# A change to a kernel

A Trainium2 kernel in raw Bass. Each change is traced through the code before it is run; then its result is given, and at the end why.

## The inputs

The reference program's inputs, by name, type and shape:

~~~text
x: float32 [6250, 256]
src: int32 [206250]
dst: int32 [206250]
L0_gnn_W1: float32 [256, 256]
L0_gnn_b1: float32 [256]
L0_gnn_W2: float32 [256, 256]
L0_gnn_b2: float32 [256]
L0_mix_W_qkv: float32 [256, 768]
L0_mix_b_qkv: float32 [768]
L0_mix_W_out: float32 [256, 256]
L0_mix_b_out: float32 [256]
L0_ffn_W_fx: float32 [256, 512]
L0_ffn_b_fx: float32 [512]
L0_ffn_W_x: float32 [256, 512]
L0_ffn_b_x: float32 [512]
L0_ffn_W_slice: float32 [64, 64]
L0_ffn_b_slice: float32 [64]
L0_ffn_W_q: float32 [64, 64]
L0_ffn_W_k: float32 [64, 64]
L0_ffn_W_v: float32 [64, 64]
L0_ffn_W_out: float32 [512, 256]
L0_ffn_b_out: float32 [256]
L0_ffn_temperature: float32 [1, 8, 1, 1]
~~~

## The kernel

This version passes the check below. Parts that the changes do not touch are left out, as marked.

~~~python
from contextlib import ExitStack
import concourse.bass as bass
from concourse import mybir
ALU = mybir.AluOpType
ACT = mybir.ActivationFunctionType
F32 = mybir.dt.float32
F16 = mybir.dt.float16
BF16 = mybir.dt.bfloat16
I32 = mybir.dt.int32
AX = mybir.AxisListType
RMAX = bass.bass_isa.ReduceOp.max
P = 128
def divisor(n):
    return max(d for d in range(1, P + 1) if n % d == 0)
def reached(t, least):
    return not isinstance(t, int) or t >= least
def within(t, end):
    return not isinstance(t, int) or t < end
def pipeline(body, tiles, unroll, lead=0, lag=0):
    for t in range(-lead, tiles + lag):
        body(t, t % unroll, t // unroll)
def gps_layer(nc, x, src, dst, W1, b1, W2, b2, W_qkv, b_qkv, W_mo, b_mo,
              W_fx, b_fx, W_x, b_x, W_sl, b_sl, W_q, W_k, W_v, W_fo, b_fo, temp, out):
    N, C = x.shape
    E = src.shape[0]
    NT = P
    T = -(-N // NT)
    LAST = N - (T - 1) * NT
    NODES = T * NT
    WIN = 2
# ... lines 31 to 41 left out
    UW = 4
    UNITS = WPT // UW
    ROWL = divisor(E)
# ... lines 45 to 47 left out
    HEADS, D = 8, W_sl.shape[0]
    HG = HEADS * D
    CB = C // P
    HB = HG // P
    SH = 2048.0
    assert C == 256 and CB == 2 and D == 64 and HG == 512 and G * GW * SUPER == NODES and T % 2 == 1
    assert UW * KC <= 512 and E > SCAP and LAST > 96 and WPT == BATCHES_T * BW == UNITS * UW
    def rows(t):
        return LAST if isinstance(t, int) and t == T - 1 else NT
# ... lines 57 to 63 stand in the diff
        def sb(name, shape, dt=F32):
            return life.enter_context(nc.sbuf_tensor(name, shape, dt))
        def sem(name):
            return life.enter_context(nc.semaphore(name))
        def carve(region):
            at = [0]
            def take(shape, dt=F32):
                n = 1
                for s in shape[1:]:
                    n *= s
                words = n if dt in (F32, I32) else -(-n // 2)
                a = region[0:shape[0], at[0]:at[0] + words]
                at[0] += words
                assert at[0] <= region.shape[1], (at[0], region.shape)
                if dt != F32:
                    a = a.bitcast(dt)
                if dt == F16 and n % 2:
                    a = a[:, 0:n]
                if len(shape) == 3:
                    a = a.rearrange("p (a b) -> p a b", b=shape[2])
                if len(shape) == 4:
                    a = a.rearrange("p (a b c) -> p a b c", b=shape[2], c=shape[3])
                return a
# ... lines 87 to 92 left out
        ident = sb("ident", [P, P])
# ... lines 94 to 102 left out
        small = sb("small", [P, 24])
# ... lines 104 to 110 left out
        ones_row = sb("ones_row", [2, P])[:, :]
        peak = sb("peak", [2, 4])[:, :]
        ps = life.enter_context(nc.psum_tensor("ps", [P, 8, 512], F32))
        at_f32 = at[:, :, :].rearrange("p a b -> p (a b)").bitcast(F32)
# ... lines 115 to 120 left out
        EXPONENT = 0x7F800000
        take = carve(at_f32)
# ... lines 123 to 135 left out
        with ExitStack() as stage:
# ... lines 137 to 194 left out
            wprod, wprod_used, dve_step = sem("wprod"), sem("wprod_used"), sem("dve_step")
# ... lines 196 to 235 left out
            def _(pool):
                nc.gpsimd.memset(ident[:, :], 0.0).then_inc(ident_sem, 1)
# ... lines 238 to 269 left out
            def _(dve):
                steps = [0]
                def step(ins):
                    steps[0] += 1
                    ins.then_inc(dve_step, 1)
                    dve.wait_ge(dve_step, steps[0])
# ... lines 276 to 291 left out
                v.tensor_copy(ident16[:, :], ident[:, :]).then_inc(ident_sem, 1)
# ... lines 293 to 318 left out
                for g in range(G):
                    last = v.tensor_scalar(junk[:, g % 2, 0:ROWL], rowd[:, g, :], wfirst[:, g:g + 1], 0.0,
# ... lines 321 to 338 left out
                for g in range(G):
                    v.tensor_scalar(dl[:, g, :], dstg[:, g, :], wfirst[:, g:g + 1], None, ALU.subtract).then_inc(dl_ready, 1)
# ... lines 341 to 350 left out
                v.tensor_tensor(deg, cut[:, :, 1:], cut[:, :, 0:SUPER], ALU.subtract).then_inc(deg_made, 1)
# ... lines 352 to 359 left out
                v.tensor_reduce(small[0:GW, 0:1], some.rearrange("p g w -> p (g w)"), AX.X, ALU.add).then_inc(deg_ready, 1)
# ... lines 361 to 369 left out
            def _(pe):
# ... lines 371 to 410 left out
                t.transpose(ps[0:NT, 5, 0:T], degr, ident[0:T, 0:T]).then_inc(deg_turned, 1)
                pe.wait_ge(deg_ready, 1)
                t.matmul(ps[0:1, 0, 0:1], lhsT=small[0:GW, 0:1], rhs=ones[0:GW, 0:1], start=True, stop=True).then_inc(deg_turned, 1)
            @block.scalar
            def _(act):
                a = nc.scalar
                act.wait_ge(wt_turned, 1)
                a.copy(wvT.rearrange("p a b c -> p (a b c)"), ps[:, 1, :]).then_inc(wt_stored, 1)
                act.wait_ge(wt_turned, 2)
                a.copy(wxT.rearrange("p a b c -> p (a b c)"), ps[:, 2:4, :].rearrange("p a b -> p (a b)")).then_inc(wt_stored, 1)
                act.wait_ge(wprod, 1)
                a.copy(wvo.rearrange("p a b -> p (a b)"), ps[:, 4, :]).then_inc(wprod_used, 1)
# ... lines 423 to 430 left out
        def shifted_slot(b, u, n, ring):
            return (b + n) % ring, u + (b + n) // ring
        def count_degrees():
            with ExitStack() as stage:
# ... lines 435 to 462 left out
                def _(dve):
                    v = nc.vector
                    dve.wait_ge(g_iotas, 1)
                    def hots(r):
# ... lines 467 to 469 left out
                        v.tensor_scalar(tile_id, ids_f, 1.0 / NT, 0.5 / NT - 0.5, ALU.mult, ALU.add).then_inc(g_step, 1)
# ... lines 471 to 502 left out
        with ExitStack() as stage:
# ... lines 504 to 547 left out
            ln_step, hi_ready, fq_step, zeroed = sem("ln_step"), sem("hi_ready"), sem("fq_step"), sem("zeroed")
# ... lines 549 to 571 left out
            def _(dve):
                v = nc.vector
                v.memset(xn[:, :, C:C + 2], 1.0).then_inc(zeroed, 1)
                dve.wait_ge(zeroed, 1)
# ... lines 576 to 579 left out
                v.tensor_scalar(dun[:, :], dinv[:, :], 1.0 / SH, None, ALU.mult).then_inc(dinv_ready, 1)
                dve.wait_ge(dinv_ready, 2)
                def edge_keys(g):
# ... lines 583 to 587 left out
                    v.tensor_scalar(src_lo[:, r], srcg[:, g], P - 1, None, ALU.bitwise_and).then_inc(parts_made, 1)
# ... lines 589 to 593 left out
                    v.scalar_tensor_tensor(out=second[:, g], in0=beyond, scalar=1024.0, in1=second[:, g],
                                           op0=ALU.mult, op1=ALU.add).then_inc(parts_made, 1)
# ... lines 596 to 654 left out
            def _(pe):
                te = nc.tensor
# ... lines 657 to 735 left out
            def _(act):
# ... lines 737 to 755 left out
                def norms(t, b):
# ... lines 757 to 763 left out
                    a.activation(k4[0:rows(t), b, :], qk2[0:rows(t), b, C:2 * C], ACT.Square, scale=rqk[0:rows(t), b, 1:2]).then_inc(k4_ready, 1)
                def turned(t, b, u):
                    act.wait_ge(q2_turned, t + 1)
                    if reached(t, RING):
                        act.wait_ge(q_out[b], 16 * u)
                    a.copy(q2t_now[:, b].rearrange("p a b -> p (a b)"),
                           ps[:, 6 + b % 2, 0:CB * NT]).then_inc(q2T_stored, 1)
                a.activation(dinv[:, :], degT[:, :], ACT.Sqrt, bias=ones[:, 0:1]).then_inc(deg_root, 1)
                def low_keys(g):
# ... lines 773 to 775 left out
                    a.copy(keyl[:, g % 2], src_lo[:, g % 2]).then_inc(keyl_ready, 1)
# ... lines 777 to 805 left out
        def sum_edges(layer, halves, scratch, un):
# ... lines 807 to 825 left out
            with ExitStack() as stage:
# ... lines 827 to 849 left out
                def _(act):
                    with act.Fori(0, ROWS) as r:
                        act.wait_ge(e_dst_ids, 16 * r + 16 + 16 * rows_before)
                        nc.scalar.copy(dst_f, dst_ids).then_inc(e_dst, 1)
# ... lines 854 to 867 left out
                def _(dve):
# ... lines 869 to 871 left out
                    v.memset(small[:, 0:1], 0.0).then_inc(e_added, 1)
# ... lines 873 to 893 left out
            with ExitStack() as stage:
# ... lines 895 to 897 left out
                def _(pool):
                    pool.wait_ge(e_scale, s0 + 1)
                    nc.gpsimd.partition_all_reduce(small[:, 3:4], small[:, 2:3], P, RMAX).then_inc(e_scale, 1)
                @block.scalar
                def _(act):
                    act.wait_ge(e_scale, s0 + 5)
                    nc.scalar.activation(halves[0:NT, :, 0:C], acc[0:NT], ACT.Identity,
                                         scale=small[0:NT, 7:8]).then_inc(e_scale, 1)
                @block.vector
                def _(dve):
                    v = nc.vector
                    v.tensor_reduce(small[0:NT, 2:3], acc[0:NT].rearrange("p t c -> p (t c)"), AX.X, ALU.max,
                                    apply_absolute_value=True).then_inc(e_scale, 1)
                    dve.wait_ge(e_scale, s0 + 2)
                    v.tensor_scalar(small[:, 4:5], small[:, 3:4], 1e-30, None, ALU.max).then_inc(e_scale, 1)
                    dve.wait_ge(e_scale, s0 + 3)
                    v.tensor_scalar(small[:, 5:6].bitcast(I32), small[:, 4:5].bitcast(I32), EXPONENT, None, ALU.bitwise_and)
                    v.tensor_scalar(small[:, 6:7].bitcast(I32), small[:, 4:5].bitcast(I32), EXPONENT, EXPONENT,
                                    ALU.bitwise_and, ALU.bitwise_xor).then_inc(e_scale, 1)
                    dve.wait_ge(e_scale, s0 + 4)
                    v.tensor_scalar(small[:, 7:8], small[:, 6:7], 2.0 ** 13, None, ALU.mult)
                    v.tensor_scalar(small[:, 8:9], small[:, 5:6], 2.0 ** -14, None, ALU.mult).then_inc(e_scale, 1)
# ... lines 920 to 929 left out
        with ExitStack() as stage:
# ... lines 931 to 940 left out
            peaks, peak_row = ps[0:2, 4, 384:512], ps[:, 4, 380:382]
# ... lines 942 to 952 left out
            summed, low_ready, agg_ready = sem("summed"), sem("low_ready"), sem("agg_ready")
# ... lines 954 to 957 left out
            def _(pool):
                g = nc.gpsimd
                def self_loops(t, b):
                    last = (UNITS - 1) * UW * WIN
# ... lines 962 to 965 left out
                def lower(t, b):
                    pool.wait_ge(z_ready, t + 1)
                    g.tensor_tensor(hs2[0:NT, bass.ds(t, 1), C:2 * C].rearrange("p t c -> p (t c)"), zs[0:NT, b, :],
                                    hs2[0:NT, bass.ds(t, 1), 0:C].rearrange("p t c -> p (t c)"),
                                    ALU.subtract).then_inc(low_made, 1)
# ... lines 971 to 977 left out
            def _(dve):
                v = nc.vector
                def column_norms():
# ... lines 981 to 985 left out
                    v.tensor_scalar(rn, rn, float(N) ** -0.5, None, ALU.mult).then_inc(rn_step, 1)
                def weights_of_q2():
                    dve.wait_ge(mkv_product, 1)
                    for c in range(CB):
                        v.scalar_tensor_tensor(out=mp[:, c, :], in0=bvw_kept, scalar=kx[:, c, C:C + 1],
                                               in1=ps[:, 3, c * C:(c + 1) * C], op0=ALU.mult, op1=ALU.add).then_inc(m_kept, 1)
# ... lines 992 to 995 left out
                def widest():
                    v.tensor_reduce(small[:, 13:14], b1b[:, :], AX.X, ALU.max, apply_absolute_value=True)
                    v.tensor_reduce(small[:, 9:10], wlog_f, AX.X, ALU.max, apply_absolute_value=True).then_inc(scale_step, 1)
                def widest_of_all():
                    dve.wait_ge(scale_step, 3)
                    v.tensor_reduce(peak[:, 0:1], peaks, AX.X, ALU.max).then_inc(scale_step, 1)
                    dve.wait_ge(scale_step, 4)
                    v.tensor_scalar(peak[:, 2:4], ident[0:2, 0:2], peak[:, 0:1], None, ALU.mult).then_inc(scale_step, 1)
                def scales():
# ... lines 1005 to 1010 left out
                    v.tensor_scalar(small[:, 18:20].bitcast(I32), small[:, 14:16].bitcast(I32), EXPONENT, EXPONENT,
                                    ALU.bitwise_and, ALU.bitwise_xor).then_inc(scale_step, 1)
                    dve.wait_ge(scale_step, 10)
                    v.tensor_scalar(small[:, 20:22], small[:, 16:18], 2.0 ** -14, None, ALU.mult)
                    v.tensor_scalar(small[:, 22:24], small[:, 18:20], 2.0 ** 13, None, ALU.mult).then_inc(scale_step, 1)
# ... lines 1016 to 1018 left out
                    v.tensor_scalar(wscaled, wlog_f, small[:, 22:23], None, ALU.mult).then_inc(scale_step, 1)
# ... lines 1020 to 1025 left out
                def hots(t, i):
# ... lines 1027 to 1029 left out
                    for keys, iota, hot, width in ((key_hi, iota_hi, hot_hi, KC), (key_lo, iota_lo, hot_lo, P)):
                        last = v.tensor_tensor(hot[:, s, :].rearrange("p (q k r) -> p q k r", k=width, r=2),
# ... lines 1032 to 1034 left out
                    last.then_inc(hot_ready, 1)
# ... lines 1036 to 1040 left out
                def bias(t, b):
# ... lines 1042 to 1044 left out
                    v.scalar_tensor_tensor(out=zb[0:NT, b, :], in0=ps[0:NT, 5, b * C:(b + 1) * C],
                                           scalar=dun[0:NT, bass.ds(t, 1)], in1=b1b[0:NT, :],
                                           op0=ALU.mult, op1=ALU.add).then_inc(zb_ready, 1)
                def tile(t, b, u):
                    for i in range(BATCHES_T):
# ... lines 1050 to 1063 left out
                        if t == 1 and i == 0:
                            dve.wait_ge(scale_step, 6)
                            v.tensor_copy(small[:, 11:13], peak_row).then_inc(scale_step, 1)
# ... lines 1067 to 1073 left out
            def _(pe):
                te = nc.tensor
# ... lines 1076 to 1099 left out
                def turn_peaks():
                    pe.wait_ge(scale_step, 2)
                    te.transpose(peaks, small[:, 9:11], ident[:, :]).then_inc(scale_step, 1)
                def spread_peaks():
                    pe.wait_ge(scale_step, 5)
                    te.matmul(peak_row, lhsT=ones_row, rhs=peak[:, 2:4], start=True, stop=True).then_inc(scale_step, 1)
                def aggregate(t, b, ks):
                    for k in ks:
# ... lines 1108 to 1117 left out
                        if k == T - 1:
                            mm.then_inc(summed, 1)
# ... lines 1120 to 1155 left out
            def _(act):
                a = nc.scalar
                def store(t, m, b, u):
                    act.wait_ge(built, t * WPT + (m + 1) * UW)
                    if m == 0 and reached(t, 2):
                        act.wait_ge(summed, t - 1)
# ... lines 1162 to 1166 left out
                def lows(t, b):
                    act.wait_ge(summed, t + 1)
                    if reached(t, 2):
                        act.wait_ge(agg_ready, t - 1)
                    a.copy(low[0:NT, b, :], ps[0:NT, 2 + b, C:2 * C]).then_inc(low_ready, 1)
                def keep(t, b):
# ... lines 1173 to 1175 left out
                    a.copy(aggT[:, b].rearrange("p a b -> p (a b)"), ps[:, 4, b * CB * NT:(b + 1) * CB * NT]).then_inc(aggT_ready, 1)
                def relu(t, b):
# ... lines 1178 to 1182 left out
                    for to in (zs[0:NT, b, :], hs2[0:NT, bass.ds(t, 1), 0:C].rearrange("p t c -> p (t c)")):
                        last = a.activation(to, zb[0:NT, b, :], ACT.Relu, scale=dsc[0:NT, bass.ds(t, 1)])
                    last.then_inc(z_ready, 1)
                def tile(t, b, u):
                    for m in range(UNITS):
                        if within(t, T - 1):
                            store(t + 1, m, *shifted_slot(b, u, 1, 2))
                        if t == -1 and m == 2:
                            act.wait_ge(kx_turned, 1)
                            a.copy(kxT.rearrange("p a b c -> p (a b c)"), ps[:, 2, :]).then_inc(kxT_kept, 1)
                            a.activation(rn, kx[:, :, C + 2], ACT.Sqrt).then_inc(rn_step, 1)
                        if t == 0 and m == 0:
                            a.activation(square, w1[:, :, :].rearrange("p a b -> p (a b)"), ACT.Square,
                                         accum_out=small[:, 10:11]).then_inc(scale_step, 1)
                        if t == 1 and m == 2:
                            act.wait_ge(scale_step, 7)
                            a.activation(small[:, 15:16], small[:, 12:13], ACT.Sqrt, scale=float(C * P)).then_inc(scale_step, 1)
# ... lines 1200 to 1216 left out
        take = carve(key_lo[:, :].bitcast(F32))
        sT = take([P, CB, HB, P])
        w_sum = take([P, HB])
        w_acc = take([P, HB, NT])
        take = carve(key_hi[:, :].bitcast(F32))
        w2 = take([P, CB, C])
        b2b = take([P, C])
        x1 = hs_f32.rearrange("p (t c) -> p t c", c=C)
        late_f = big_f[:, T * C:]
        FINAL_WORDS = CB * HG + HB * C + HG + 3 * P + C
        take = carve(late_f[:, T * C - FINAL_WORDS:])
        wfx = take([P, CB, HG])
        wfo = take([P, HB, C])
        bfx = take([P, HG])
        bdq = take([P, P])
        bdk = take([P, P])
# ... lines 1233 to 1239 stand in the diff
        kT = take([P, HB, P])
        vv = take([P, HB, P])
        sc = take([P, HB, D])
# ... lines 1243 to 1248 left out
        zeroed, loaded = sem("f_zeroed"), sem("f_loaded")
        WS = 2.0 ** 15
        with ExitStack() as stage:
# ... lines 1252 to 1257 left out
            xn2h = take([P, 2, C], F16)
            xn2l = take([P, 2, C], F16)
            xn2T = take([P, 2, 2, CB * NT], F16)
            lg = take([P, 2, HEADS, D])
            ew = take([P, 2, HEADS, D])
# ... lines 1263 to 1268 stand in the diff
            mv = take([P, 2, 2])
            rstd = take([P, 2])
            w2_loaded = sem("w2_loaded")
            at_loaded, base_loaded = [sem(f"l2_at_loaded{b}") for b in range(2)], [sem(f"l2_base_loaded{b}") for b in range(2)]
            w_out = [sem(f"w_out{b}") for b in range(2)]
            summed, aggT_ready, multiplied = sem("l2_summed"), sem("l2_aggT_ready"), sem("l2_multiplied")
            x1_ready, ln_step, xn2_ready = sem("x1_ready"), sem("l2_ln_step"), sem("xn2_ready")
            xn2_turned, xn2T_ready, logits_ready = sem("xn2_turned"), sem("xn2T_ready"), sem("logits_ready")
# ... lines 1277 to 1283 stand in the diff
            def _(sp):
                sp.dma_start(w2, W2.rearrange("(b p) n -> p b n", p=P)).then_inc(w2_loaded, 16)
                sp.dma_start(b2b, b2.rearrange("(a n) -> a n", a=1).to_broadcast([P, C])).then_inc(w2_loaded, 16)
                def tile(t, b, u):
                    if reached(t, 2):
                        sp.wait_ge(summed, t - 1)
# ... lines 1290 to 1295 left out
                pipeline(tile, T, 2)
            @block.tensor
            def _(pe):
                te = nc.tensor
                def sum_tile(t, b, u, k):
# ... lines 1301 to 1309 left out
                    if k == T - 1:
                        mm.then_inc(summed, 1)
# ... lines 1312 to 1317 left out
                def mix(t, b, u):
# ... lines 1319 to 1321 left out
                    for i, w in enumerate((wvo[:, 0, :], wvo[:, 1, :], mkv[:, 0, :], mkv[:, 1, :])):
                        mm = te.matmul(ps[:, 2, 0:C], lhsT=turned_in[:, b, i, :], rhs=w, start=(i == 0), stop=(i == 2 * CB - 1))
                    mm.then_inc(mixed, 1)
                def turn_x(t, b):
                    pe.wait_ge(xn2_ready, t + 1)
                    for h, x_half in enumerate((xn2h, xn2l)):
                        for c in range(CB):
                            n = h * CB + c
                            mm = te.matmul(ps[:, 3, n * NT:(n + 1) * NT], lhsT=x_half[0:NT, b, c * P:(c + 1) * P],
                                           rhs=ident16[0:NT, 0:NT], start=True, stop=True)
                    mm.then_inc(xn2_turned, 1)
                def logits(t, b):
                    pe.wait_ge(xn2T_ready, t + 1)
                    for c in range(CB):
                        for xh, wh in ((0, 0), (0, 1), (1, 0)):
                            mm = te.matmul(ps[0:NT, 4, :], lhsT=xn2T[:, b, xh, c * NT:(c + 1) * NT], rhs=wlog16[:, wh, c, :],
                                           start=(c == 0 and xh == wh == 0), stop=(c == CB - 1 and xh == 1))
                    mm.then_inc(logits_ready, 1)
# ... lines 1340 to 1346 stand in the diff
                                           rhs=ident16[0:rows(t), 0:rows(t)], start=(w_half is ewh), stop=(w_half is ewl))
                    mm.then_inc(w_turned, 1)
                    for c in range(CB):
                        for w_half, x_half in ((ewh, xn2h), (ewl, xn2h), (ewh, xn2l)):
                            mm = te.matmul(ps[:, 6 + c, :], lhsT=x_half[0:rows(t), b, c * P:(c + 1) * P],
                                           rhs=w_half[0:rows(t), b, :], start=False, stop=False, skip_group_check=True)
                    mm.then_inc(s_added, 1)
                def tile(t, b, u):
                    for k in range(T):
                        if reached(t, 0) and within(t, T):
                            sum_tile(t, b, u, k)
                        if reached(t, 1) and within(t, T + 1):
                            if k == 3:
                                mix(t - 1, *shifted_slot(b, u, -1, 2))
# ... lines 1361 to 1371 left out
            def _(dve):
                v = nc.vector
                def norm(t, b, u):
                    dve.wait_ge(multiplied, t + 1)
                    v.scalar_tensor_tensor(out=zb[0:NT, b, :], in0=ps[0:NT, 3, 0:C], scalar=dun2[0:NT, bass.ds(t, 1)],
                                           in1=b2b[0:NT, :], op0=ALU.mult, op1=ALU.add).then_inc(zb_ready, 1)
# ... lines 1378 to 1384 left out
                    v.bn_stats(st[0:NT, b, :], x1[0:NT, t, :]).then_inc(ln_step, 1)
# ... lines 1386 to 1393 left out
                    for x_part in (xn2, xn2h):
                        v.tensor_scalar(x_part[0:NT, b, :], x1[0:NT, t, :], mv[0:NT, b, 0:1], rstd[0:NT, b:b + 1],
                                        ALU.subtract, ALU.mult).then_inc(xn2_step, 1)
                    dve.wait_ge(xn2_step, 3 * t + 3)
                    v.tensor_tensor(xn2l[0:NT, b, :], xn2[0:NT, b, :], xn2h[0:NT, b, :], ALU.subtract).then_inc(xn2_ready, 1)
                def shift(t, b):
# ... lines 1400 to 1404 left out
                    v.tensor_reduce(hmax[0:NT, b, :], lg[0:NT, b], AX.X, ALU.max).then_inc(soft_step, 1)
                    dve.wait_ge(soft_step, 6 * t + 2)
                    v.tensor_tensor(lg[0:NT, b], lg[0:NT, b],
                                    hmax[0:NT, b, :].rearrange("p (h o) -> p h o", o=1).to_broadcast([NT, HEADS, D]),
                                    ALU.subtract).then_inc(shifted, 1)
                def divide(t, b):
                    dve.wait_ge(exp_ready, t + 1)
                    v.tensor_reduce(hsum[0:NT, b, :], ew[0:NT, b], AX.X, ALU.add).then_inc(soft_step, 1)
# ... lines 1413 to 1415 left out
                    v.scalar_tensor_tensor(out=ew[0:NT, b], in0=ew[0:NT, b], scalar=WS,
                                           in1=hsum[0:NT, b, :].rearrange("p (h o) -> p h o", o=1)
                                           .to_broadcast([NT, HEADS, D]), op0=ALU.mult, op1=ALU.mult).then_inc(soft_step, 1)
                def split(t, b):
                    dve.wait_ge(soft_step, 6 * t + 5)
                    ewf = ew[0:NT, b].rearrange("p h d -> p (h d)")
# ... lines 1422 to 1445 stand in the diff
                    a.copy(xn2T[:, b].rearrange("p a b -> p (a b)"), ps[:, 3, 0:2 * CB * NT]).then_inc(xn2T_ready, 1)
                    act.wait_ge(shifted, t + 1)
                    a.activation(ew[0:NT, b], lg[0:NT, b], ACT.Exp).then_inc(exp_ready, 1)
                def turned(t, b, u):
                    act.wait_ge(w_turned, t + 1)
                    if reached(t, 2):
# ... lines 1452 to 1466 stand in the diff
                    act.wait_ge(w_out[b], 16 * len(range(b, T, 2)))
# ... lines 1468 to 1475 stand in the diff
                               (wfo, W_fo.rearrange("(b p) n -> p b n", p=P)),
                               (bfx, b_fx.rearrange("(a n) -> a n", a=1).to_broadcast([P, HG])),
                               (bfb, b_fo.rearrange("(a n) -> a n", a=1).to_broadcast([P, C]))):
                    pool.dma_start(to, of).then_inc(loaded, 16)
                pool.wait_ge(zeroed, 1)
                for to, of in ((bdq, W_q), (bdk, W_k), (bdv, W_v)):
# ... lines 1482 to 1488 stand in the diff
                        g.tensor_tensor(base_in[:, b, :], base_in[:, b, :], bvo, ALU.add).then_inc(biased, 1)
# ... lines 1490 to 1496 stand in the diff
        with ExitStack() as stage:
            pe_step, dve_step, act_step = sem("f_pe_step"), sem("f_dve_step"), sem("f_act_step")
# ... lines 1499 to 1510 stand in the diff
                for t in range(T):
                    if t >= SLOTS:
                        sp.wait_ge(mixed, t - SLOTS + 1)
                    if t >= IN_SEMS:
                        sp.wait_ge(w_in[t % IN_SEMS], 16 * (t // IN_SEMS))
                    sp.dma_start(turned_rows[t % SLOTS], wT_dram[bass.ds(t, 1)].rearrange("t p n -> (t p) n")
                                 ).then_inc(w_in[t % IN_SEMS], 16)
            @block.gpsimd
            def _(pool):
# ... lines 1520 to 1526 stand in the diff
                pe.wait_ge(loaded, 160)
                for p in range(HB):
                    for i in range(CB):
                        mm = te.matmul(ps[:, 2, p * P:(p + 1) * P], lhsT=sT[:, i, p, :], rhs=wfx[:, i, p * P:(p + 1) * P],
                                       start=(i == 0), stop=(i == CB - 1))
                mm.then_inc(pe_step, 1)
                pe.wait_ge(dve_step, 1)
                for p in range(HB):
                    mm = te.transpose(ps[:, 3, p * P:(p + 1) * P], tok[:, p, :], ident[:, :])
                mm.then_inc(pe_step, 1)
                pe.wait_ge(act_step, 1)
                for p in range(HB):
                    te.matmul(ps[:, 4, p * P:(p + 1) * P], lhsT=bdq, rhs=tokT[:, p, :], start=True, stop=True)
                for p in range(HB):
                    te.matmul(ps[:, 5, p * P:(p + 1) * P], lhsT=bdk, rhs=tokT[:, p, :], start=True, stop=True)
                for p in range(HB):
                    mm = te.matmul(ps[:, 6, p * P:(p + 1) * P], lhsT=tokT[:, p, :], rhs=bdv, start=True, stop=True)
                mm.then_inc(pe_step, 1)
                pe.wait_ge(act_step, 2)
                pe.wait_ge(dve_step, 2)
# ... lines 1547 to 1556 stand in the diff
                mm.then_inc(pe_step, 1)
                pe.wait_ge(act_step, 5)
                for p in range(HB):
                    mm = te.matmul(ps[:, 2 + p // 2, (p % 2) * C:(p % 2 + 1) * C], lhsT=oT[:, p, :], rhs=wfo[:, p, :],
# ... lines 1561 to 1574 stand in the diff
                a = nc.scalar
                def flat(y):
                    return y.rearrange("p a b -> p (a b)")
                act.wait_ge(pe_step, 2)
                a.copy(flat(tokT), ps[:, 3, :]).then_inc(act_step, 1)
# ... lines 1580 to 1593 stand in the diff
                act.wait_ge(rows_out, 16 * T)
            @block.vector
            def _(dve):
                v = nc.vector
                own = sem("f_own")
                n = [0]
                def step(ins):
# ... lines 1601 to 1612 stand in the diff
                        v.scalar_tensor_tensor(out=tok[r, p, h * D:(h + 1) * D], in0=bfx[r, c], scalar=w_sum[r, p:p + 1],
                                               in1=ps[r, 2, c], op0=ALU.mult, op1=ALU.add).then_inc(own, 1)
                n[0] += 2 * HB
                dve.wait_ge(own, n[0])
                for p in range(HB):
                    last = v.tensor_scalar(tok[:, p, :], tok[:, p, :], wrec[:, p:p + 1], None, ALU.mult)
# ... lines 1619 to 1624 stand in the diff
                    s = ps[r, 7, :].rearrange("p (a b) -> p a b", b=P)[:, :, h * D:(h + 1) * D]
                    step(v.tensor_reduce(smax[r, :], s, AX.X, ALU.max))
                    last = v.tensor_tensor(sc[r], s, smax[r, :].rearrange("p (a o) -> p a o", o=1)
                                           .to_broadcast([D, HB, D]), ALU.subtract)
                last.then_inc(dve_step, 1)
                dve.wait_ge(act_step, 3)
                step(v.tensor_reduce(ssum, sc, AX.X, ALU.add))
                step(v.reciprocal(ssum, ssum))
                for h in range(2):
                    r = slice(h * D, (h + 1) * D)
# ... lines 1635 to 1646 stand in the diff
        'L0_ffn_temperature']
def kernel(**inputs):
    import numpy as _np
# ... lines 1650 to 1654 left out
    for name in _INS:
        a = _np.ascontiguousarray(inputs[name])
        arrays[f"in_{name}_dram"] = a
        args.append(nc.dram_tensor(f"in_{name}_dram", a.shape, _mybir.dt.from_np(a.dtype), kind="ExternalInput").ap())
    out = nc.dram_tensor("out_0_dram", inputs["x"].shape, _mybir.dt.float32, kind="ExternalOutput").ap()
# ... lines 1660 to 1662 left out
~~~

## The check

Each version is built for the chip and then run in the instruction-level simulator with its race detector on. The run must end, and the outputs must be finite and agree with the reference within bounds. A version can fail by a data race, a semaphore race, a deadlock, NaN or inf, wrong values, a read of memory that it has not written, or a refusal by the build. The simulator fills memory that was never written with NaN and refuses most reads of bytes that still belong to an earlier tile.

## Change 1, to the kernel above

~~~diff
--- before.py
+++ after.py
@@ -57,7 +57,7 @@
     deg_dram = nc.dram_tensor("deg_scratch", (NODES,), F32, kind="Internal").ap()
     at_dram = nc.dram_tensor("at_scratch", (T, P, T * P), F16, kind="Internal").ap()
     xT_dram = nc.dram_tensor("xT_scratch", (T, P, 2 * CB * NT), F32, kind="Internal").ap()
-    wT_dram = nc.dram_tensor("wT_scratch", (T, P, HB * NT), F32, kind="Internal").ap()
+    wT_dram = nc.dram_tensor("wT_scratch", (T, P, 2 * HB * NT), F16, kind="Internal").ap()
     h_dram = nc.dram_tensor("h_scratch", (NODES, C), F32, kind="Internal").ap()
     src_dram = nc.dram_tensor("src_scratch", (E + CAP,), I32, kind="Internal").ap()
     with ExitStack() as life:
@@ -1233,7 +1233,7 @@
         bdv = take([P, P])
         bfb = take([P, C])
         take = carve(late_f[:, 0:T * C - FINAL_WORDS])
-        pmat = take([P, HB, C])
+        pmat = take([P, 2, HB, C], F16)
         tok = take([P, HB, P])
         tokT = take([P, HB, P])
         qT = take([P, HB, P])
@@ -1263,6 +1263,7 @@
             ewh = take([P, 2, HG], F16)
             ewl = take([P, 2, HG], F16)
             wt = take([P, 2, HB, NT])
+            wt16 = take([P, 2, 2, HB * NT], F16)
             hmax = take([P, 2, HEADS])
             hsum = take([P, 2, HEADS])
             st = take([P, 2, 6])
@@ -1277,7 +1278,7 @@
             shifted, exp_ready, soft_step, w_ready = sem("shifted"), sem("exp_ready"), sem("soft_step"), sem("w_ready")
             w_turned, wt_ready, w_added, s_added = sem("w_turned"), sem("wt_ready"), sem("w_added"), sem("s_added")
             zb_ready, std_ready, xn2_step = sem("l2_zb_ready"), sem("l2_std_ready"), sem("xn2_step")
-            acc_ready = sem("acc_ready")
+            wt_low = sem("wt_low")
             biased, mixed = sem("l2_biased"), sem("l2_mixed")
             block = stage.enter_context(nc.Block())
             @block.sync
@@ -1340,7 +1341,7 @@
                 def weigh(t, b):
                     pe.wait_ge(w_ready, t + 1)
                     if reached(t, 1):
-                        pe.wait_ge(wt_ready, t)
+                        pe.wait_ge(wt_ready, 2 * t - 1)
                     for p in range(HB):
                         for w_half in (ewh, ewl):
                             mm = te.matmul(ps[:, 5, p * NT:p * NT + rows(t)], lhsT=w_half[0:rows(t), b, p * P:(p + 1) * P],
@@ -1422,24 +1423,31 @@
                     v.tensor_copy(ewh[0:NT, b, :], ewf).then_inc(soft_step, 1)
                     dve.wait_ge(soft_step, 6 * t + 6)
                     v.tensor_tensor(ewl[0:NT, b, :], ewf, ewh[0:NT, b, :], ALU.subtract).then_inc(w_ready, 1)
+                def low_turned(t, b):
+                    dve.wait_ge(wt_ready, 2 * t + 2)
+                    v.scalar_tensor_tensor(out=wt16[:, b, 1], in0=wt[:, b].rearrange("p a b -> p (a b)"), scalar=WS,
+                                           in1=wt16[:, b, 0], op0=ALU.mult, op1=ALU.subtract).then_inc(wt_low, 1)
                 def tile(t, b, u):
-                    if reached(t, 0):
+                    if reached(t, 2):
+                        low_turned(t - 2, b)
+                    if within(t, T):
                         norm(t, b, u)
                         shift(t, b)
                         divide(t, b)
                         split(t, b)
                 dve.wait_ge(w2_loaded, 32)
-                pipeline(tile, T, 2)
+                pipeline(tile, T, 2, lag=2)
                 dve.wait_ge(s_added, T)
                 v.tensor_scalar(sT[:, 0].rearrange("p a b -> p (a b)"), ps[:, 6, :], 1.0 / WS, None, ALU.mult)
             @block.scalar
             def _(act):
                 a = nc.scalar
-                def rest(t, b):
+                def keep_sums(t, b):
                     act.wait_ge(summed, t + 1)
                     if reached(t, 2):
                         act.wait_ge(multiplied, t - 1)
                     a.copy(aggT[:, b].rearrange("p a b -> p (a b)"), ps[:, b, 0:CB * NT]).then_inc(aggT_ready, 1)
+                def rest(t, b):
                     act.wait_ge(ln_step, 2 * t + 2)
                     a.activation(rstd[0:NT, b:b + 1], mv[0:NT, b, 1:2], ACT.Sqrt, bias=eps[0:NT, 0:1]).then_inc(std_ready, 1)
                     act.wait_ge(xn2_turned, t + 1)
@@ -1452,15 +1460,22 @@
                         act.wait_ge(w_out[b], 16 * u)
                         act.wait_ge(w_added, t - 1)
                     a.mul(wt[:, b].rearrange("p a b -> p (a b)"), ps[:, 5, 0:HB * NT], 1.0 / WS).then_inc(wt_ready, 1)
-                    act.wait_ge(wt_ready, t + 1)
+                    act.wait_ge(wt_ready, 2 * t + 1)
+                    a.mul(wt16[:, b, 0], wt[:, b].rearrange("p a b -> p (a b)"), WS).then_inc(wt_ready, 1)
+                def keep_turned(t, b):
+                    act.wait_ge(wt_low, t + 1)
                     act.dma_start(wT_dram[bass.ds(t, 1)].rearrange("t p n -> (t p) n"),
-                                  wt[:, b].rearrange("p a b -> p (a b)")).then_inc(w_out[b], 16)
+                                  wt16[:, b].rearrange("p a b -> p (a b)")).then_inc(w_out[b], 16)
                 def tile(t, b, u):
                     if within(t, T):
+                        keep_sums(t, b)
+                    if reached(t, 2):
+                        turned(t - 2, *shifted_slot(b, u, -2, 2))
+                    if within(t, T):
                         rest(t, b)
-                    if reached(t, 1):
-                        turned(t - 1, *shifted_slot(b, u, -1, 2))
-                pipeline(tile, T, 2, lag=1)
+                    if reached(t, 2):
+                        keep_turned(t - 2, b)
+                pipeline(tile, T, 2, lag=2)
                 act.wait_ge(s_added, T)
                 a.mul(sT[:, 1].rearrange("p a b -> p (a b)"), ps[:, 7, :], 1.0 / WS)
                 for b in range(2):
@@ -1468,8 +1483,7 @@
             @block.gpsimd
             def _(pool):
                 g = nc.gpsimd
-                g.memset(w_acc, 0.0).then_inc(acc_ready, 1)
-                for z in (bdq, bdk, bdv):
+                for z in (w_acc, bdq, bdk, bdv):
                     last = g.memset(z, 0.0)
                 last.then_inc(zeroed, 1)
                 for to, of in ((wfx, W_fx.rearrange("(b p) n -> p b n", p=P)),
@@ -1482,7 +1496,6 @@
                     for h in range(2):
                         pool.dma_start(to[h * D:(h + 1) * D, h * D:(h + 1) * D], of).then_inc(loaded, 16)
                 pool.wait_ge(loaded, 160)
-                pool.wait_ge(acc_ready, 1)
                 def tile(t, b, u):
                     if within(t, T - 2):
                         pool.wait_ge(base_loaded[b], 32 * u + 64)
@@ -1490,7 +1503,7 @@
                     if reached(t, 0):
                         pool.wait_ge(xn2_ready, t + 1)
                         g.tensor_tensor(x1[0:NT, t, :], x1[0:NT, t, :], bfb, ALU.add)
-                        pool.wait_ge(wt_ready, t + 1)
+                        pool.wait_ge(wt_ready, 2 * t + 1)
                         g.tensor_tensor(w_acc[:, :, 0:rows(t)], w_acc[:, :, 0:rows(t)], wt[:, b, :, 0:rows(t)], ALU.add).then_inc(w_added, 1)
                         pool.wait_ge(w_added, t + 1)
                 pipeline(tile, T, 2, lead=2)
@@ -1499,12 +1512,13 @@
             early = hs2.rearrange("p t c -> p (t c)").bitcast(F32)
             SLOTS_1, SLOTS_2 = T * C // (HB * NT), T * P // (HB * NT)
             SLOTS = SLOTS_1 + SLOTS_2
-            turned_rows = [(early if s < SLOTS_1 else at_f32)[:, n * HB * NT:(n + 1) * HB * NT]
+            peaks, peak_row = ps[0:2, 5, 0:P], ps[:, 5, P:P + 2]
+            turned_rows = [(early if s < SLOTS_1 else at_f32)[:, n * HB * NT:(n + 1) * HB * NT].bitcast(F16)
                            for s in range(SLOTS) for n in (s if s < SLOTS_1 else s - SLOTS_1,)]
             IN_SEMS = 4
             w_in = [sem(f"w_in{r}") for r in range(IN_SEMS)]
             mixed, summed = sem("f_mixed"), sem("f_summed")
-            rows_out, cleared, pmat_ready = sem("rows_out"), sem("f_cleared"), sem("pmat_ready")
+            rows_out, pmat_ready = sem("rows_out"), sem("pmat_ready")
             block = stage.enter_context(nc.Block())
             @block.sync
             def _(sp):
@@ -1520,7 +1534,7 @@
                 g = nc.gpsimd
                 for z in (tok, at_w):
                     last = g.memset(z, 0.0)
-                last.then_inc(cleared, 1)
+                last.then_inc(zeroed, 1)
             @block.tensor
             def _(pe):
                 te = nc.tensor
@@ -1547,10 +1561,14 @@
                 for p in range(HB):
                     mm = te.matmul(ps[:, 7, p * P:(p + 1) * P], lhsT=qT[:, p, :], rhs=kT[:, p, :], start=True, stop=True)
                 mm.then_inc(pe_step, 1)
-                pe.wait_ge(dve_step, 4)
+                pe.wait_ge(dve_step, 3)
+                te.transpose(peaks, small[:, 9:11], ident[:, :]).then_inc(pe_step, 1)
+                pe.wait_ge(dve_step, 5)
                 for p in range(HB):
                     mm = te.transpose(ps[:, 0, p * P:(p + 1) * P], at_w[:, p, :], ident[:, :])
                 mm.then_inc(pe_step, 1)
+                pe.wait_ge(dve_step, 6)
+                te.matmul(peak_row, lhsT=ones_row, rhs=peak[:, 2:4], start=True, stop=True).then_inc(pe_step, 1)
                 pe.wait_ge(act_step, 4)
                 for p in range(HB):
                     mm = te.matmul(ps[:, 1, p * P:(p + 1) * P], lhsT=vv[:, p, :], rhs=atT[:, p, :], start=True, stop=True)
@@ -1561,14 +1579,18 @@
                                    start=True, stop=True)
                     if p % 2 == 1:
                         mm.then_inc(pe_step, 1)
-                pe.wait_ge(pmat_ready, 2)
+                pe.wait_ge(pmat_ready, 3)
                 for t in range(T):
                     pe.wait_ge(w_in[t % IN_SEMS], 16 * (t // IN_SEMS + 1))
                     if t >= 4:
                         pe.wait_ge(summed, t - 3)
-                    for p in range(HB):
-                        mm = te.matmul(ps[0:rows(t), 4 + t % 4, 0:C], lhsT=turned_rows[t % SLOTS][:, p * NT:p * NT + rows(t)],
-                                       rhs=pmat[:, p, :], start=(p == 0), stop=(p == HB - 1))
+                    for wh, mh in ((0, 0), (1, 0), (0, 1)):
+                        if t == 0 and mh == 1:
+                            pe.wait_ge(pmat_ready, 4)
+                        for p in range(HB):
+                            at_w16 = (wh * HB + p) * NT
+                            mm = te.matmul(ps[0:rows(t), 4 + t % 4, 0:C], lhsT=turned_rows[t % SLOTS][:, at_w16:at_w16 + rows(t)],
+                                           rhs=pmat[:, mh, p, :], start=(wh == mh == p == 0), stop=(mh == 1 and p == HB - 1))
                     mm.then_inc(mixed, 1)
             @block.scalar
             def _(act):
@@ -1580,14 +1602,17 @@
                 act.wait_ge(pe_step, 3)
                 a.mul(flat(qT), ps[:, 4, :], float(D) ** -0.5)
                 a.copy(flat(vv), ps[:, 6, :]).then_inc(act_step, 1)
-                act.wait_ge(dve_step, 3)
+                act.wait_ge(dve_step, 4)
                 a.activation(sc, sc, ACT.Exp).then_inc(act_step, 1)
-                act.wait_ge(pe_step, 5)
+                act.wait_ge(pe_step, 6)
                 a.copy(flat(atT), ps[:, 0, :]).then_inc(act_step, 1)
-                act.wait_ge(pe_step, 6)
+                act.wait_ge(pe_step, 8)
                 a.copy(flat(oT), ps[:, 1, :]).then_inc(act_step, 1)
-                act.wait_ge(pe_step, 8)
-                a.copy(pmat[:, 2:4].rearrange("p a b -> p (a b)"), ps[:, 3, :]).then_inc(pmat_ready, 1)
+                act.wait_ge(dve_step, 7)
+                for i in range(2):
+                    act.wait_ge(pe_step, 9 + i)
+                    a.activation(pmat[:, 0, 2 * i:2 * i + 2].rearrange("p a b -> p (a b)"), ps[:, 2 + i, :], ACT.Identity,
+                                 scale=small[:, 15:16]).then_inc(pmat_ready, 1)
                 for t in range(T):
                     act.wait_ge(summed, t + 1)
                     act.dma_start(out[bass.ds(t * NT, rows(t)), :], x1[0:rows(t), t, :]).then_inc(rows_out, 16)
@@ -1601,12 +1626,14 @@
                     n[0] += 1
                     ins.then_inc(own, 1)
                     dve.wait_ge(own, n[0])
+                dve.wait_ge(loaded, 160)
+                v.tensor_reduce(small[:, 10:11], wfo.rearrange("p a b -> p (a b)"), AX.X, ALU.max, apply_absolute_value=True)
                 step(v.tensor_reduce(w_sum, w_acc, AX.X, ALU.add))
                 step(v.tensor_scalar(wrec, w_sum, 1e-5, None, ALU.add))
                 step(v.reciprocal(wrec, wrec))
                 dve.wait_ge(pe_step, 1)
                 dve.wait_ge(loaded, 160)
-                dve.wait_ge(cleared, 1)
+                dve.wait_ge(zeroed, 2)
                 for p in range(HB):
                     for h in range(2):
                         r, c = slice(h * D, (h + 1) * D), slice((2 * p + h) * D, (2 * p + h + 1) * D)
@@ -1619,6 +1646,8 @@
                 last.then_inc(dve_step, 1)
                 dve.wait_ge(pe_step, 3)
                 v.tensor_copy(kT.rearrange("p a b -> p (a b)"), ps[:, 5, :]).then_inc(dve_step, 1)
+                dve.wait_ge(act_step, 2)
+                v.tensor_reduce(small[:, 9:10], vv.rearrange("p a b -> p (a b)"), AX.X, ALU.max, apply_absolute_value=True).then_inc(dve_step, 1)
                 dve.wait_ge(pe_step, 4)
                 for h in range(2):
                     r = slice(h * D, (h + 1) * D)
@@ -1635,12 +1664,29 @@
                     last = v.tensor_tensor(at_w[r, :, h * D:(h + 1) * D], sc[r],
                                            ssum[r, :].rearrange("p (a o) -> p a o", o=1).to_broadcast([D, HB, D]), ALU.mult)
                 last.then_inc(dve_step, 1)
-                dve.wait_ge(pe_step, 7)
-                v.tensor_copy(pmat[:, 0:2].rearrange("p a b -> p (a b)"), ps[:, 2, :]).then_inc(pmat_ready, 1)
+                dve.wait_ge(pe_step, 5)
+                step(v.tensor_reduce(peak[:, 0:1], peaks, AX.X, ALU.max))
+                v.tensor_scalar(peak[:, 2:4], ident[0:2, 0:2], peak[:, 0:1], None, ALU.mult).then_inc(dve_step, 1)
+                dve.wait_ge(pe_step, 8)
+                step(v.tensor_copy(small[:, 11:13], peak_row))
+                step(v.tensor_scalar(small[:, 13:14], small[:, 11:12], small[:, 12:13], float(D), ALU.mult, ALU.mult))
+                step(v.tensor_scalar(small[:, 13:14], small[:, 13:14], 1e-30, None, ALU.max))
+                v.tensor_scalar(small[:, 14:15].bitcast(I32), small[:, 13:14].bitcast(I32), EXPONENT, None, ALU.bitwise_and)
+                step(v.tensor_scalar(small[:, 15:16].bitcast(I32), small[:, 13:14].bitcast(I32), EXPONENT, EXPONENT,
+                                     ALU.bitwise_and, ALU.bitwise_xor))
+                v.tensor_scalar(small[:, 16:17], small[:, 14:15], 2.0 ** -14 / WS, None, ALU.mult)
+                v.tensor_scalar(small[:, 15:16], small[:, 15:16], 2.0 ** 13, None, ALU.mult).then_inc(dve_step, 1)
+                dve.wait_ge(dve_step, 7)
+                for i in range(2):
+                    dve.wait_ge(pmat_ready, 1 + i if i == 0 else 3)
+                    v.scalar_tensor_tensor(out=pmat[:, 1, 2 * i:2 * i + 2].rearrange("p a b -> p (a b)"), in0=ps[:, 2 + i, :],
+                                           scalar=small[:, 15:16], in1=pmat[:, 0, 2 * i:2 * i + 2].rearrange("p a b -> p (a b)"),
+                                           op0=ALU.mult, op1=ALU.subtract).then_inc(pmat_ready, 1)
                 for t in range(T):
                     dve.wait_ge(mixed, t + 1)
-                    v.tensor_tensor(x1[0:rows(t), t, :], ps[0:rows(t), 4 + t % 4, 0:C], x1[0:rows(t), t, :],
-                                    ALU.add).then_inc(summed, 1)
+                    v.scalar_tensor_tensor(out=x1[0:rows(t), t, :], in0=ps[0:rows(t), 4 + t % 4, 0:C],
+                                           scalar=small[0:rows(t), 16:17], in1=x1[0:rows(t), t, :],
+                                           op0=ALU.mult, op1=ALU.add).then_inc(summed, 1)
 _INS = ['x', 'src', 'dst', 'L0_gnn_W1', 'L0_gnn_b1', 'L0_gnn_W2', 'L0_gnn_b2', 'L0_mix_W_qkv', 'L0_mix_b_qkv',
         'L0_mix_W_out', 'L0_mix_b_out', 'L0_ffn_W_fx', 'L0_ffn_b_fx', 'L0_ffn_W_x', 'L0_ffn_b_x', 'L0_ffn_W_slice',
         'L0_ffn_b_slice', 'L0_ffn_W_q', 'L0_ffn_W_k', 'L0_ffn_W_v', 'L0_ffn_W_out', 'L0_ffn_b_out',
~~~

### Trace

1. Hunks in order.
   - `wT_dram` becomes F16 with 2·HB·NT columns.
   - `pmat` becomes [P,2,HB,C] F16.
   - `wt16` is added; `wt_low` replaces `acc_ready`.
   - `weigh` waits `2 * t - 1`.
   - DVE gains `low_turned` and lag 2.
   - ACT splits `rest` into `keep_sums` and `rest`, and `turned` into `turned` and `keep_turned`, both turned parts at lag 2.
   - Pool merges the `w_acc` memset into `zeroed` and waits `2 * t + 1`.
   - Final stage: `peaks`/`peak_row` in bank 5, F16 `turned_rows`, `cleared` folded into `zeroed`, PE/ACT/DVE step numbers moved, a range scale in `small`, three products per tile, and a rescaled final add.

2. Sizes. HB=4 and NT=128, so the old row was 512 fp32 words. The new row is 1024 F16, again 2048 bytes. A slot of 512 words bitcast to F16 gives 1024 columns, matching the DMA. The largest `at_w16` is (1·4+3)·128=896, plus 128 ends at 1024. `pmat` has 2·4·256=2048 halves, or 1024 words, as before. `wt16` adds 2·2·512 halves, or 1024 words (4 KiB). Its carving region is in left-out lines and the sum cannot be formed.

3. `wt_ready` counts. `turned(t)` raises it to 2t+1 after `wt` and to 2t+2 after the high half. `act.wait_ge(wt_ready, 2 * t + 1)` stands between them. Pool reads `wt` at 2t+1. `weigh(t)` overwrites bank 5 after 2t-1, the PSUM read of tile t-1. For t=1 that is 1, for t=5 it is 9. The second ACT instruction reads SBUF, so bank 5 is free by then.

4. Can `wt` or `wt16` be overwritten too early? At lag 2, `shifted_slot(b,u,-2,2)` gives b and u-1. Tile 2 uses b=0, u=1 and waits `w_out[0]` at 16, the store of tile 0. That store follows `wt_low` 1, hence DVE's read of `wt` and write of the low half. `w_added` at t-1=1 covers Pool's read of tile 0. Tile 3 is symmetric with b=1. DVE's low half for tile 2 waits `wt_ready` 6, which follows the same waits. Both uses are ordered.

5. Can the new lags deadlock? ACT iteration 5 is keep_sums(5), turned(3), rest(5), keep_turned(3). DVE iteration 5 is low_turned(3), then norm(5) to split(5). low_turned(3) needs only turned(3), ahead of rest(5) on ACT. keep_turned(3) needs `wt_low` 4, already issued before norm(5). turned(3) needs w_turned 4 and keep_sums(5) needs `summed` 6. PE's weigh(3) needs turned(2), which sits after keep_sums(4), hence after sum_tile(4). Placing weigh(3) in PE iteration 5 closes it; in iteration 4, before the last k, it would not. Its call lies in left-out lines 1361 to 1371. The printed lines show no cycle.

6. Tail. DVE and ACT both run t=T and T+1, covering tiles T-2 and T-1 once each. `w_out[b]` receives one 16 per tile, matching the closing `len(range(b, T, 2))`.

7. Pool. `last` is now the `bdv` memset, after `w_acc`. The Trainium skill warns that Pool order is not a barrier between Q7 cores, yet `pool.wait_ge(zeroed, 1)` precedes the accumulation. The final-stage memset raises `zeroed` to 2, and DVE waits for 2. No other producer appears.

8. Final step counts.
   - DVE: 1 tok, 2 kT, 3 max of vv, 4 shifted scores, 5 at_w, 6 `peak[:,2:4]`, 7 scales.
   - PE: 1 fx, 2 tok turned, 3 q/k/v, 4 scores, 5 peaks, 6 at_w turned, 7 peak_row, 8 bank 1, 9 and 10 banks 2 and 3.
   - ACT: 1 tokT, 2 vv, 3 exp, 4 atT, 5 oT.
   
   The waits match: exp on dve 4, atT on pe 6, oT on pe 8, peak row on dve 6. DVE's wait on pe 8 needs act 4, which needs pe 6 and dve 5, already past. ACT's wait for dve 7 comes after act 5. No cycle.

9. Bank 5. PE writes `peaks` after dve 3, so kT's read (dve 2) is over. `peak_row` is written after dve 6, past the `peaks` reduction. DVE copies `peak_row` before dve 7, and tile 1 reuses bank 5 only after `pmat_ready` 3. The collision rule in the Trainium skill's PSUM page is respected.

10. Is `pmat_ready` ambiguous? ACT adds twice and DVE twice. DVE's first needs 1, which only ACT's first can give. Value 3 needs ACT's two and DVE's first, since DVE's second waits for 3. PE's 3 therefore means both high halves, and 4 means all. ACT reads bank 2 before DVE does; DVE reads bank 3 only at 3, after ACT. ACT on bank 3 beside DVE on bank 2 is a different bank.

11. Who writes `small` before each read? Column 10 is from `wfo` after loaded 160, column 9 from vv after act 2. Both precede dve 3 on the VectorE FIFO. Columns 11 to 13 each pass through `step`; column 14 precedes the `step` on 15, so column 16 reads a finished value. ACT and the subtraction read column 15 after dve 7. The final add's column 16 precedes that too. `ident`, `ones_row` and `peak` have their own tensors.

12. Values. Attention rows sum to one and each head block contracts D=64 terms, so D·max|v|·max|w| bounds `pmat`. With exponent k, column 15 becomes 2^(1-k)·2^13=2^(14-k), giving values below 2^15. Column 16 is 2^(k-14)/WS, the exact inverse including WS. `wt16` tops out near 2^15, inside fp16. The products hi·hi, lo·hi and hi·lo omit only lo·lo. `start` holds once, at wh=mh=p=0, and `stop` on the last p. The mid-group wait for tile 0 touches no bank. Each new DVE operation has one PSUM input at most.

13. Everything traced is ordered. The riskiest access is the reuse of `wt16[:, b]`, closed by `act.wait_ge(w_out[b], 16 * u)` behind `wt_low`. Remaining doubt is the left-out `weigh` position and the carved region. The forecast is that it passes.

Verdict before the run: it passes the check (chance of passing: 80 in 100).

### Result

The version passed the check. It also gave the right result on a Trainium2 chip.

## Why change 1 passed

A near version failed with a data race:

~~~text
PsumBankConflict: PSUM bank conflict (core 0): DVE READ(ps) and the earlier Activation READ(ps) both use PSUM bank 5, partitions 0-31, and nothing orders them: the earlier instruction is Activation instruction #1454 and engine DVE is only synchronized with Activation instructions through #1453.
Prior Instruction I-29928 : ACT Activation out=[dt.float32@big_set+19712:[[25088, 128], [1, 512]]] in=[dt.float32@ps_set+2560:[[4096, 128], [1, 512]], 0, 0.000030517578125, 0] func=ActivationFunctionType.Identity  update:S[wt_ready]++1
[cut]
~~~

From that version to this one (the hunks that bear on the fault; one other is left out):

~~~diff
--- before.py
+++ after.py
@@ -1342,5 +1342,5 @@
                     pe.wait_ge(w_ready, t + 1)
                     if reached(t, 1):
-                        pe.wait_ge(wt_low, t)
+                        pe.wait_ge(wt_ready, 2 * t - 1)
                     for p in range(HB):
                         for w_half in (ewh, ewl):
@@ -1425,6 +1425,7 @@
                     v.tensor_tensor(ewl[0:NT, b, :], ewf, ewh[0:NT, b, :], ALU.subtract).then_inc(w_ready, 1)
                 def low_turned(t, b):
-                    dve.wait_ge(wt_ready, 2 * t + 1)
-                    v.tensor_tensor(wt16[:, b, 1], ps[:, 5, 0:HB * NT], wt16[:, b, 0], ALU.subtract).then_inc(wt_low, 1)
+                    dve.wait_ge(wt_ready, 2 * t + 2)
+                    v.scalar_tensor_tensor(out=wt16[:, b, 1], in0=wt[:, b].rearrange("p a b -> p (a b)"), scalar=WS,
+                                           in1=wt16[:, b, 0], op0=ALU.mult, op1=ALU.subtract).then_inc(wt_low, 1)
                 def tile(t, b, u):
                     if reached(t, 2):
@@ -1459,6 +1460,7 @@
                         act.wait_ge(w_out[b], 16 * u)
                         act.wait_ge(w_added, t - 1)
-                    a.copy(wt16[:, b, 0], ps[:, 5, 0:HB * NT]).then_inc(wt_ready, 1)
                     a.mul(wt[:, b].rearrange("p a b -> p (a b)"), ps[:, 5, 0:HB * NT], 1.0 / WS).then_inc(wt_ready, 1)
+                    act.wait_ge(wt_ready, 2 * t + 1)
+                    a.mul(wt16[:, b, 0], wt[:, b].rearrange("p a b -> p (a b)"), WS).then_inc(wt_ready, 1)
                 def keep_turned(t, b):
                     act.wait_ge(wt_low, t + 1)
@@ -1645,5 +1647,6 @@
                 dve.wait_ge(pe_step, 3)
                 v.tensor_copy(kT.rearrange("p a b -> p (a b)"), ps[:, 5, :]).then_inc(dve_step, 1)
-                v.tensor_reduce(small[:, 9:10], ps[:, 6, :], AX.X, ALU.max, apply_absolute_value=True).then_inc(dve_step, 1)
+                dve.wait_ge(act_step, 2)
+                v.tensor_reduce(small[:, 9:10], vv.rearrange("p a b -> p (a b)"), AX.X, ALU.max, apply_absolute_value=True).then_inc(dve_step, 1)
                 dve.wait_ge(pe_step, 4)
                 for h in range(2):
~~~

The easiest place to break was PSUM bank 5 while each turned tile is split into halves. Here one instruction evacuates it: ACT's `a.mul(wt[:, b]...)`. ACT then waits `2 * t + 1` and makes the high half from SBUF. DVE waits `2 * t + 2` and builds the low half with `in0=wt[:, b]`, also SBUF. PE refills bank 5 after `wait_ge(wt_ready, 2 * t - 1)`, exactly the evacuation of tile t-1.

In the near version ACT read bank 5 twice, first the `wt16` copy, then the `wt` mul. DVE waited only `2 * t + 1`, the copy, and read `ps[:, 5, 0:HB * NT]` itself. The message names the unordered pair: DVE's read and the ACT Activation with scale 0.000030517578125 = 2^-15 = 1/WS, at `ps_set+2560` = 5·512, that is, bank 5. DVE was synchronized one instruction short, through #1453 and not #1454.

The deciding rule is in the message and in the Trainium skill's PSUM page: two engines on one bank and quadrant need an order, reads against reads included.

The near version's DVE maximum over `ps[:, 6, :]` beside ACT's copy of `vv` had the same shape; that pair was not reported. Here `dve.wait_ge(act_step, 2)` and the SBUF `vv` avoid it. This version ran correctly on the chip; the near version on a chip is not run.

The trace in hindsight. The forecast was right. Steps 3 and 4 decided it: bank 5 is released at 2t-1, and both halves come from `wt`. They treat bank 5 as PE's reuse problem and never ask whether DVE and ACT could read it together, the near version's failure; step 9 applies the collision rule only to the final stage. Step 11 states the `vv` wait without naming the bank 6 risk it removes. Steps 2 and 5 rested on left-out lines, the carved region and the place of `weigh`; the pass settles both for this build, with no space refusal and no deadlock.

To carry over. When a change adds a second consumer of a PSUM result on another engine, list every ACT and DVE read of that bank and check that a semaphore orders each pair, even read against read. A wait on the first of two ACT reads does not cover the second.
